# A change to a kernel

A Trainium2 kernel in raw Bass. Each change is traced through the code before it is run; then its result is given, and at the end why.

## The kernel

This version passes the check below. Parts that the changes do not touch are left out, as marked.

~~~python
from contextlib import ExitStack
import numpy as np
import concourse.bass as bass
from concourse import mybir
ALU = mybir.AluOpType
ACT = mybir.ActivationFunctionType
AX = mybir.AxisListType
F32 = mybir.dt.float32
F32R = mybir.dt.float32r
U32 = mybir.dt.uint32
I32 = mybir.dt.int32
P = 128
D = 256
KC = D // P
NSEQ, SEQ = 4, 256
T = NSEQ * SEQ
NB = T // P
HALF = 512
NH = T // HALF
EPS = 1e-5
HEADS, GROUPS, HD = 16, 4, 16
# ... lines 22 to 33 left out
DI, DS, DCONV, DTR = 512, 16, 4, 128
DB = DI // P
# ... lines 36 to 38 left out
FI = 688
FB = [(m * P, min(P, FI - m * P)) for m in range((FI + P - 1) // P)]
LUT = 16
LUTW = KC * FI * 2 + len(FB) * D
# ... lines 43 to 45 left out
class Core:
    def __init__(self, nc, ctx):
        self.nc, self.ctx, self.used, self.at, self.size = nc, ctx, [], {}, {}
    def sem(self, name):
        self.used.append(self.nc.alloc_semaphore(name=name))
        return self.used[-1]
# ... lines 52 to 62 left out
    def sb(self, ctx, name, shape, dt=F32):
        made = ctx.enter_context(self.nc.sbuf_tensor(name, shape, dt))
        self.size[made.name] = 4 * int(np.prod(shape[1:]))
        self.at[made.name] = self.nc.sbuf_base - self.size[made.name]
        return made
    def over(self, name, shape, under, dt=F32, skip=0):
        assert skip + np.prod(shape[1:]) * 4 <= self.size[under.name] and self.size[under.name] % 32 == 0
        return self.nc.alloc_sbuf_tensor_at(name, shape, dt, offset=self.at[under.name] + skip)
# ... lines 71 to 74 left out
        return under, self.nc.alloc_sbuf_tensor_at(over, over_shape, F32R, offset=self.nc.sbuf_base - size)
    def ps(self, ctx, name, shape):
        return ctx.enter_context(self.nc.psum_tensor(name, shape, F32))
def seq_view(ap, seg, lo):
    return ap.rearrange("p (b s) -> p b s", s=seg)[:, :, lo:lo + SEQ]
def constants(c, g):
    nc = c.nc
    s_set, s_const = c.sem("s_set"), c.sem("s_const")
    with nc.Block() as block:
        @block.gpsimd
        def _(e):
# ... lines 86 to 92 left out
            e.affine_select(out=g.ident[:, :], in_=g.ident[:, :], compare_op=ALU.not_equal, fill=1.0,
                            base=0, pattern=[[-1, P]], channel_multiplier=1).then_inc(s_const, 1)
            e.affine_select(out=g.gmask[:, :], in_=g.gmask[:, :], compare_op=ALU.is_ge, fill=0.0,
                            base=0, pattern=[[-HD, 8]], channel_multiplier=1).then_inc(s_set, 1)
            e.wait_ge(s_set, 3)
# ... lines 98 to 104 stand in the diff
    s_stat, s_aggr, s_var, s_sd, s_r, s_xn, s_tp, s_ev, s_hi, s_lo = map(
        sem, "stat aggr var sd r xn tp ev hi lo".split())
    with ExitStack() as ctx:
        taken = stats is not None
        stats = stats if taken else c.sb(ctx, name + "_stats", [P, NB, 6])
        mv = c.sb(ctx, name + "_mv", [P, NB, 2])
        sm = c.sb(ctx, name + "_sm", [P, 5, NB])
# ... lines 112 to 118 stand in the diff
                if beside:
                    beside()
            @block.vector
            def _(e):
                for n in range(NB) if not taken else ():
                    if loads:
                        e.wait_ge(loads[n // 2], 16)
                    e.bn_stats(stats[:, n, :], src[:, n, :]).then_inc(s_stat, 1)
# ... lines 127 to 149 left out
                for k in range(KC):
                    if lo is not None:
                        e.wait_ge(s_hi, k + 1)
                        e.tensor_tensor(lo[:, k, :], ps[:, k, :], hi[:, k, :].bitcast(F32),
                                        ALU.subtract).then_inc(s_lo, 1)
            @block.scalar
            def _(e):
                e.wait_ge(s_var, 1)
                e.activation(sd, var, ACT.Sqrt).then_inc(s_sd, 1)
                for k in range(KC):
                    if k in vector_copies:
                        continue
# ... lines 162 to 172 stand in the diff
            @block.tensor
            def _(e):
                for k in range(KC):
                    for n in range(NB):
                        e.wait_ge(s_xn, n + 1)
                        e.transpose(ps[:, k, n * P:(n + 1) * P], xn[:, n, k * P:(k + 1) * P],
                                    g.ident[:, :]).then_inc(s_tp, 1)
def attention(c, g, wt, beside):
    nc = c.nc
    sem = c.sem
    s_q, s_k, s_v, s_qh, s_ql, s_kf, s_kh, s_kl, s_ke, s_kd, s_ve, s_km, s_xb = map(
        sem, [f"at_{n}" for n in "q k v qh ql kf kh kl ke kd ve km xb".split()])
    s_vz, s_bn = c.sem("at_vz"), c.sem("at_bn")
    s_vc, s_pn = c.counters("at_", "vc pn", nc.gpsimd)
    s_sc, s_pt, s_pv, s_op = c.counters("at_", "sc pt pv op", nc.tensor)
    s_mx, s_pe, s_ri, s_x = c.counters("at_", "mx pe ri x", nc.vector)
    s_ex, s_oe, s_qc = c.counters("at_", "ex oe qc", nc.scalar)
    NP = 4
    U = QB * HJ
    SCORES, NORMAL, TURN, VALUES, PROJECT, RESIDUAL = 3, 4, 5, 6, 7, 8
    with ExitStack() as ctx:
# ... lines 194 to 207 left out
                def _(e):
                    beside()
# ... lines 210 to 229 left out
                def _(e):
                    e.tensor_tensor(m2[:, :], g.gmask[:, 0:GROUPS], g.gmask[:, GROUPS:], ALU.add).then_inc(s_km, 1)
                    e.wait_ge(wt.at_in, wt.at_n)
                    e.tensor_tensor(g.x[:, :, :], g.x[:, :, :],
                                    wt.bout[:, :].unsqueeze(1).broadcast_to([P, NB, D]), ALU.add).then_inc(s_xb, 1)
                @block.vector
                def _(e):
                    e.wait_ge(s_k, 1)
                    e.tensor_scalar(kf[:, :], kps[:, :], wt.bk[:, 0:1], 1.0 / HD, ALU.add, ALU.mult).then_inc(s_kf, 1)
                    e.wait_ge(s_kh, 1)
                    e.tensor_tensor(klf[:, :], kf[:, :], khf[:, :].bitcast(F32), ALU.subtract).then_inc(s_kl, 1)
                    e.wait_ge(s_kl, 1)
                    e.wait_ge(s_km, 1)
                    for i in range(GROUPS):
                        e.tensor_scalar(kl[:, i, :], klf[:, :], m2[:, i:i + 1], None, ALU.mult).then_inc(s_kd, 1)
                        e.wait_ge(s_qh, i + 1)
                        e.scalar_tensor_tensor(qs[KV:P, i, :], qps[i % 2][KV:P, :], wt.bq2[KV:P, i:i + 1],
                                               qs[KV:P, i, :].bitcast(F32), ALU.add, ALU.subtract).then_inc(s_ql, 1)
                    e.wait_ge(s_v, 1)
                    e.tensor_tensor(v[:, :, :], vps[:, :, :],
                                    wt.bv[:, :].unsqueeze(1).broadcast_to([P, NB, KV]), ALU.add).then_inc(s_ve, 1)
                @block.scalar
                def _(e):
                    e.wait_ge(s_kf, 1)
                    e.activation(khf[:, :], kf[:, :], ACT.Copy).then_inc(s_kh, 1)
                    e.wait_ge(s_km, 1)
                    for j in range(HJ):
                        e.wait_ge(s_q, j + 1)
                        e.activation(qs[:, j, :], qps[j % 2][:, :], ACT.Identity,
                                     bias=wt.bq2[:, j:j + 1]).then_inc(s_qh, 1)
                        e.wait_ge(s_kh, 1)
                        e.activation(kh[:, j, :], khf[:, :].bitcast(F32), ACT.Copy,
                                     scale=m2[:, j:j + 1]).then_inc(s_ke, 1)
# ... lines 263 to 269 left out
        ri = c.sb(ctx, "ri", [P, U, GROUPS])
# ... lines 271 to 292 left out
        with nc.Block() as block:
# ... lines 294 to 326 left out
                def turn(n, u, s):
                    e.wait_ge(s_pn, START + n + 1)
                    e.wait_ge(s_pe, START + n)
                    for kb in range(QB):
                        for gg in range(GROUPS):
                            mm = e.transpose(tps[:, kb, gg, :], prob[:, u % NP, gg, kb * P:(kb + 1) * P],
                                             g.ident[:, :])
                    mm.then_inc(s_pt, 1)
# ... lines 335 to 369 left out
                def inverse(n, u, s):
                    e.wait_ge(s_ex, START + n + 1)
                    e.reciprocal(ri[:, u, :], rs[:, u, :]).then_inc(s_ri, 1)
# ... lines 373 to 393 left out
            def _(e):
# ... lines 395 to 400 left out
                def exps(n, u, s):
                    e.wait_ge(s_mx, START + n + 1)
                    e.wait_ge(s_pt, START + n - (NP - 1))
                    for gg in range(GROUPS):
                        a = e.activation(prob[:, u % NP, gg, :], sps[:, u % 2, gg, :], ACT.Exp,
                                         bias=mx[:, u, gg:gg + 1],
# ... lines 407 to 421 left out
def routing(c, g, dram, wt, ex):
    nc = c.nc
    ex.lut_in, ex.cw_out = c.sem("ex_lut_in"), c.sem("ex_cw_out")
    s_lg, s_le, s_m8, s_ix, s_if, s_eq, s_mk, s_sh, s_ex, s_me, s_sm, s_rc, s_cw, s_pr, s_tp, s_te = map(
        c.sem, [f"rt_{n}" for n in "lg le m8 ix if eq mk sh ex me sm rc cw pr tp te".split()])
    with ExitStack() as ctx:
# ... lines 428 to 431 left out
        eq = c.sb(ctx, "eq", [P, NB, TOPK, NEXP])
        mask = c.sb(ctx, "mask", [P, NB, NEXP])
# ... lines 434 to 439 stand in the diff
            @block.sync
            def _(e):
                e.dma_start(ex.wr[:, 0, :], dram["moe_w"][0, :, :]).then_inc(ex.s_w[0], 16)
                e.dma_start(ex.lut_i[:, 0:LUTW], dram["lut_idx"]).then_inc(ex.lut_in, 16)
                e.wait_ge(s_te, 1)
                e.dma_start(dram["cw"], ex.cwT[:, :]).then_inc(ex.cw_out, 16)
            @block.tensor
            def _(e):
                e.wait_ge(wt.late_in, wt.late_n)
                for n in range(NB):
                    for k in range(KC):
# ... lines 451 to 456 stand in the diff
                    mm = e.transpose(tps[:, n * P:(n + 1) * P], cw[:, n, :], g.ident[:, :])
                mm.then_inc(s_tp, 1)
            @block.vector
            def _(e):
# ... lines 461 to 482 left out
                e.tensor_tensor(mask[:, :, :], mask[:, :, :], xp[:, :, :], ALU.mult).then_inc(s_me, 1)
                e.wait_ge(s_me, 1)
                e.tensor_reduce(sm[:, 0, :], mask[:, :, :], AX.X, ALU.add).then_inc(s_sm, 1)
# ... lines 486 to 488 left out
                e.tensor_tensor(cw[:, :, 0:NEXP], mask[:, :, :], sm[:, 1, :].unsqueeze(2)
                                .broadcast_to([P, NB, NEXP]), ALU.mult).then_inc(s_cw, 1)
                e.wait_ge(s_cw, 1)
                pair = cw[:, :, 0:NEXP].rearrange("p n (c a) -> p n c a", a=2)
# ... lines 493 to 509 stand in the diff
def expert_buffers(c, ctx):
    ex = Shared()
    ex.s_w = [c.sem(f"ex_w{k}") for k in range(MOE_K)]
    ex.s_z = c.sem("ex_z")
    ex.s_wh, = c.counters("ex_", "wh", c.nc.scalar)
    ex.s_wl, = c.counters("ex_", "wl", c.nc.vector)
    ex.wr = c.sb(ctx, "wr", [P, MOE_K, MOE_WN])
    ex.wh, ex.wl = (c.sb(ctx, n, [P, MOE_K, MOE_WN], F32R) for n in ("wh", "wl"))
    ex.ah, ex.al = (c.sb(ctx, n, [P, 3, T], F32R) for n in ("ah", "al"))
# ... lines 519 to 529 left out
def experts(c, g, dram, xh, xl, ex):
    nc = c.nc
    wr, wh, wl, ah, al, s_w, s_wh, s_wl = ex.wr, ex.wh, ex.wl, ex.ah, ex.al, ex.s_w, ex.s_wh, ex.s_wl
    ZA, ZW, split_high, split_low = ex.ZA, ex.ZW, ex.split_high, ex.split_low
    s_c = [c.sem(f"ex_c{k}") for k in range(MOE_K)]
    s_g, s_u, s_d = c.counters("ex_", "g u d", nc.tensor)
    s_tc, s_a, s_le, s_al = c.counters("ex_", "tc a le al", nc.vector)
    s_si, s_ah = c.counters("ex_", "si ah", nc.scalar)
# ... lines 538 to 540 left out
    with ExitStack() as ctx:
        cwb = c.sb(ctx, "cwb", [P, 3, T])
        si = c.sb(ctx, "si", [P, 3, T])
# ... lines 544 to 574 left out
            def _(e):
                with e.Fori(0, MOE_IT) as j:
                    for k in range(K):
                        n, s = j * K + k, ESLOT[k]
                        e.wait_ge(s_d, START + n)
                        split_high(e, (k + 1) % K, j * 16 + (16 if k < K - 1 else 32))
                        e.wait_ge(s_g, START + n + 1)
                        e.activation(gps[:, :], gps[:, :], ACT.Silu).then_inc(s_si, 1)
                        e.wait_ge(s_d, START + n + 1)
                        e.wait_ge(s_a, START + n + 1)
                        e.activation(ah[:, s, :], ups[:, :], ACT.Copy).then_inc(s_ah, 1)
                e.wait_ge(s_d, START + LAST + 2)
                e.activation(yT[:, 0, :], yps[:, 0, :], ACT.Copy).then_inc(s_ye, 1)
# ... lines 588 to 618 left out
            def _(e):
                with e.Fori(0, MOE_IT) as j:
                    for k in range(K):
                        n, s = j * K + k, ESLOT[k]
                        for q in range(2):
                            e.wait_ge(s_le, START + n * 2 + q + 1)
                            e.wait_ge(s_la, START + n * 2 + q)
                            part = g.lutw[:, k * LCH:(k + 1) * LCH]
                            e.tensor_tensor(part, part, lt[:, q, :], ALU.add).then_inc(s_la, 1)
# ... lines 628 to 666 left out
NSEG = 4
# ... lines 668 to 676 left out
NEVER = 10 ** 6
WPARTS = [slice(i * D, (i + 1) * D) for i in range(2 * DI // D)]
class Side:
    def __init__(self, program):
        self.program, self.due = program, -1
    def advance(self, step):
        while self.due <= step:
            self.due = next(self.program, NEVER)
    def finish(self):
        self.advance(NEVER - 1)
# ... lines 687 to 714 left out
    w.count = 6 * 16
# ... lines 716 to 720 left out
def mamba(c, g, dram, wt, ws, acc, hh, hl, sc):
    nc = c.nc
# ... lines 723 to 729 stand in the diff
    s_rb, s_rc = ([sem(f"row_{n}{i}") for i in range(ROWS)] for n in "bc")
    s_da, s_ub, s_sc, s_hv, s_hp, s_av, s_ap, s_sk, s_g, s_om, s_oa = map(
        sem, "da ub sc hv hp av ap sk g om oa".split())
    xi, sz, dt, u, raw, e1 = sc.xi, sc.sz, sc.dt, sc.u, sc.raw, sc.e1
    RB, RC, uB, hS, hV, hP = sc.RB, sc.RC, sc.uB, sc.hS, sc.hV, sc.hP
    with ExitStack() as ctx:
        ya = [c.ps(ctx, f"ya{i}", [P, HALF]) for i in range(2)]
# ... lines 737 to 742 stand in the diff
        def in_rows(e, k, m, to, done):
            terms = [(wp, x, q) for q in range(KC) for wp, x in ((sc.wh, hh), (sc.wh, hl), (sc.wl, hh))]
            for i, (wp, x, q) in enumerate(terms):
                if i == 3:
                    yield
                mm = e.matmul(to[:, :], wp[:, q, m * P:(m + 1) * P], x[:, q, half_of(k)], start=i == 0,
                              stop=i == len(terms) - 1)
            mm.then_inc(done, 1)
# ... lines 751 to 831 left out
        def out_tensor(e, k, t0):
            w = ws[k // 2]
            e.wait_ge(s_g, DB * (k + 1))
            e.wait_ge(s_u, DB * min(k + 2, NSEG))
            e.wait_ge(s_dtc, DB * min(k + 2, NSEG))
            for m in range(KC):
                if k + m:
                    e.wait_ge(s_oa, KC * k + m)
                for q in range(DB):
                    mm = e.matmul(S2[:, :], w.out[:, q, m * P:(m + 1) * P], sz[:, k % 2, q, :], start=q == 0,
                                  stop=q == DB - 1)
# ... lines 843 to 852 stand in the diff
            yield from project_tensor(e, k)
            yield 26
            if k == 1:
                yield from gate_tensor(e, k, [26, 28, 30, 32])
            else:
                yield from out_tensor(e, k - 2, 26)
# ... lines 859 to 1021 left out
        def split_vector(e):
            for i, p in enumerate(WPARTS):
                yield 59 + 2 * i
                e.wait_ge(s_wp, i + 1)
                e.wait_ge(s_wh, len(WPARTS) + i + 1)
                e.tensor_tensor(sc.wl[:, :, p], S0[:, :].rearrange("p (k n) -> p k n", k=KC),
                                sc.wh[:, :, p].bitcast(F32), ALU.subtract).then_inc(s_wl, 1)
        def out_vector(e, k, t0):
# ... lines 1030 to 1036 stand in the diff
            e.tensor_tensor(DTB[d][:, :], DTB[d][:, :], u[:, k % 2, d, :], ALU.add).then_inc(s_dt, 1)
            e.wait_ge(s_dt, DB * k + d + 1)
            e.tensor_tensor(u[:, k % 2, d, :], DTB[d][:, :], xi[:, k % 2, d, :], ALU.mult).then_inc(s_u, 1)
# ... lines 1040 to 1055 left out
        with nc.Block() as block:
            @block.sync
            def _(e):
# ... lines 1059 to 1061 left out
                for i in range(rows + BEHIND):
# ... lines 1063 to 1069 left out
                    if r >= 0:
                        if r >= ROWS:
                            e.wait_ge(s_hv, vector_steps(2 * (r - ROWS) + 2))
                            e.wait_ge(s_hp, pool_steps(2 * (r - ROWS) + 2))
# ... lines 1074 to 1079 stand in the diff
                e.wait_ge(ws[0].ready, ws[0].count)
                for m in range(DB):
                    for t in range(DCONV):
                        e.tensor_scalar(sc.dg[:, m, t, :], g.ident[:, :], ws[0].cvw[:, m, t:t + 1], None,
                                        ALU.mult).then_inc(s_dg, 1)
                for w in ws:
                    e.wait_ge(w.ready, w.count)
                    for d in range(DB):
                        e.tensor_scalar(w.dD[:, d, :], g.ident[:, :], w.Dv[:, d:d + 1], None,
                                        ALU.mult).then_inc(s_dd, 1)
# ... lines 1090 to 1113 left out
            def _(e):
                for h in range(NH):
                    for m in range(KC):
                        e.wait_ge(s_in, KC * h + m + 1)
                        hs = half_of(h)
                        e.activation(acc[:, m, hs], INB[h][m][:, :], ACT.Gelu,
                                     bias=wt.b_in[:, m:m + 1]).then_inc(s_h, 1)
# ... lines 1121 to 1162 left out
                def low(k):
                    for i, p in enumerate(WPARTS):
                        e.wait_ge(s_wh, i + 1)
                        e.tensor_tensor(sc.wl[:, :, p], sc.win[:, :, p], sc.wh[:, :, p].bitcast(F32),
                                        ALU.subtract).then_inc(s_wl, 1)
# ... lines 1168 to 1220 left out
            def _(e):
                def add(n, at, done):
                    return e.matmul(ya[n % 2][:, :], g.ident[:, :], at, start=False, stop=False,
                                    skip_group_check=True).then_inc(done, 1)
# ... lines 1225 to 1237 left out
                for pair in range(STEPS // PSTEP):
# ... lines 1239 to 1243 left out
                    for i, n in enumerate(summed(pair)):
# ... lines 1245 to 1251 left out
                        if on_pool(n):
                            k = pool_steps(n)
                            e.wait_ge(s_hp, k + 1)
                            add(n, hP[:, k % PBUF, :], s_ap)
                        else:
                            k = vector_steps(n)
                            e.wait_ge(s_hv, k + 1)
                            add(n, hV[:, k % CBUF, :], s_av)
# ... lines 1260 to 1399 stand in the diff
    pass
def build(nc, dram, out):
    with ExitStack() as ctx:
        c = Core(nc, ctx)
        g = Shared()
        g.x = c.sb(ctx, "x", [P, NB, D])
        g.feat = c.sb(ctx, "feat", [P, KC, T])
        g.lutw = c.sb(ctx, "lutw", [P, MOE_K * LCH])
        g.ident = c.sb(ctx, "ident", [P, P])
# ... lines 1409 to 1414 left out
        wt = Shared()
        chunks = lambda name: dram[name].rearrange("(k p) n -> p k n", p=P)
        wt.gate, wt.w_in, wt.w_out = (c.sb(ctx, n, [P, KC, w]) for n, w in
                                      (("gate", NEXP), ("w_in", D), ("w_out", D)))
        wt.b_in, wt.b_out = c.sb(ctx, "b_in", [P, KC]), c.sb(ctx, "b_out", [P, D])
        wt.ln = c.sb(ctx, "ln_gb", [P, 2, KC])
        s_x = [c.kept(f"x_in{q}") for q in range(NB // 2)]
        g.stats = c.sb(ctx, "x_stats", [P, NB, 6])
        wt.at_in, wt.late_in = c.kept("at_in"), c.kept("late_in")
        at = ctx.enter_context(ExitStack())
        wt.wq2, wt.wk2, wt.wv = (c.sb(at, n, [P, KC, w]) for n, w in (
            ("wq2", HJ * P), ("wk2", P), ("wv", KV)))
        wt.wout = c.sb(at, "wout", [P, HJ, D])
        wt.bq2, wt.bk, wt.bv, wt.bout = (c.sb(at, n, [P, w]) for n, w in (
            ("bq2", HJ), ("bk", 1), ("bv", KV), ("bout", D)))
# ... lines 1430 to 1458 left out
        with ExitStack() as moe:
            g.lut_f = c.sb(moe, "lut_f", [P, MOE_K * LCH])
            xh = c.sb(moe, "xh", [P, KC, T], F32R)
            xl = c.sb(moe, "xl", [P, KC, T], F32R)
            layernorm(c, g, "ln2", g.x, g.feat, hi=xh, lo=xl, stats=g.stats)
            ex = expert_buffers(c, moe)
            ex.lut_i = g.lut_f.bitcast(I32)
# ... lines 1466 to 1473 stand in the diff
                w.cvw, w.cvb = c.sb(mm, dr + "_cvw", [P, DB, DCONV]), c.sb(mm, dr + "_cvb", [P, DB])
                w.dtb = c.sb(mm, dr + "_dtb", [P, DB])
                w.out, w.dD = c.sb(mm, dr + "_w_o", [P, DB, D]), c.sb(mm, dr + "_dD", [P, DB, P])
            sc.wh = c.sb(mm, "wh_in", [P, KC, 2 * DI], F32R)
            sc.win, sc.wl = c.sb_twice(mm, "win", [P, KC, 2 * DI], "wl_in", [P, KC, 2 * DI])
# ... lines 1479 to 1481 left out
            sc.xi, sc.sz, sc.dt, sc.u = (c.sb(mm, n, [P, 2, DB, HALF]) for n in ("xi", "sz", "dt", "u"))
# ... lines 1483 to 1487 left out
            sc.bcr = c.over("bcr", [2 * DS, HALF], g.feat, skip=12 * HALF)
# ... lines 1489 to 1491 left out
                dt_weights(nc.sync, dram, "fm", sc)
            layernorm(c, g, "ln3", g.x, g.feat, xn=c.over("ln3_xn", [P, NB, D], sc.u), beside=first_weights)
# ... lines 1494 to 1508 stand in the diff
    from concourse.bass_utils import run_bass_kernel_spmd
    f = {k: np.asarray(v) for k, v in inputs.items()}
    def columns(v):
        return v.reshape(-1, P).T
    def by_hidden(gate, up, down, count):
        rows = count * P
        flat = [w.transpose(1, 0, 2).reshape(KC, P, count, P).transpose(2, 1, 0, 3).reshape(count, P, KC * P)
# ... lines 1516 to 1528 left out
    down = np.zeros((len(FB) * P, D), f["L1_ffn_down_idx"].dtype)
    down[:FI] = f["L1_ffn_down_idx"].T
    down = down.reshape(len(FB), P, D).transpose(1, 0, 2).reshape(P, len(FB) * D)
# ... lines 1532 to 1558 left out
~~~

## The check

Each version is built for the chip and then run in the instruction-level simulator with its race detector on. The run must end, and the outputs must be finite and agree with the reference within bounds. A version can fail by a data race, a semaphore race, a deadlock, NaN or inf, wrong values, a read of memory that it has not written, or a refusal by the build. The simulator fills memory that was never written with NaN and refuses most reads of bytes that still belong to an earlier tile. The race detector takes semaphore waits and drains, with what follows from them, as order. Queue order serves between TensorE's matmuls and transposes, except in the row-tile case below; on another engine it does not order a compute instruction's write after an earlier compute instruction's read, whatever the distance. It also counts as data races, when nothing orders them, two engines on one PSUM bank and 32-partition quadrant, reads included; two matmuls from different row tiles of one tiling mode into one bank and quadrant; and two Pool instructions in which different Q7 cores both read or both write the same 16 partitions, the cores being counted from each operand's start partition. A wait on an engine's compute instruction covers its earlier compute instructions. Most reads of SBUF or PSUM bytes last written under another tensor's name are refused, padding included.

## Change 1, to the kernel above

~~~diff
--- before.py
+++ after.py
@@ -98,7 +98,7 @@
             e.affine_select(out=g.gmask[:, :], in_=g.gmask[:, :], compare_op=ALU.is_ge, fill=0.0,
                             base=HD - 1, pattern=[[HD, 8]], channel_multiplier=-1).then_inc(s_const, 1)
             e.wait_ge(s_const, 4)
-def layernorm(c, g, name, src, feat=None, gamma=None, beta=None, hi=None, lo=None, loads=None, stats=None,
+def layernorm(c, g, name, src, feat=None, hi=None, lo=None, loads=None, stats=None,
               beside=None, xn=None):
     nc = c.nc
     sem = lambda n: c.sem(f"{name}_{n}")
@@ -112,7 +112,7 @@
         xn = c.sb(ctx, name + "_xn", [P, NB, D]) if xn is None else xn
         ps = c.ps(ctx, name + "_ps", [P, KC, T])
         var, sd, r, q = (sm[:, i, :] for i in range(4))
-        vector_copies = [1] if gamma is None and hi is None else []
+        vector_copies = [1] if hi is None else []
         with nc.Block() as block:
             @block.sync
             def _(e):
@@ -162,11 +162,8 @@
                     e.wait_ge(s_tp, NB * (k + 1))
                     if hi is not None:
                         e.activation(hi[:, k, :], ps[:, k, :], ACT.Copy).then_inc(s_hi, 1)
-                    elif gamma is None:
+                    else:
                         e.activation(feat[:, k, :], ps[:, k, :], ACT.Copy).then_inc(s_ev, 1)
-                    else:
-                        e.activation(feat[:, k, :], ps[:, k, :], ACT.Identity, bias=beta[:, k:k + 1],
-                                     scale=gamma[:, k:k + 1]).then_inc(s_ev, 1)
                 for k in range(KC) if hi is not None and feat is not None else ():
                     e.wait_ge(s_lo, k + 1)
                     e.activation(feat[:, k, :], ps[:, k, :], ACT.Copy).then_inc(s_ev, 1)
@@ -434,6 +431,9 @@
         xp = c.sb(ctx, "xp", [P, NB, NEXP])
         sm = c.sb(ctx, "rsm", [P, 2, NB])
         cw = c.sb(ctx, "cw", [P, NB, NCW])
+        gw, mean, off = c.sb(ctx, "gw", [P, KC, D]), c.sb(ctx, "mean", [P, P]), c.sb(ctx, "off", [P, KC, P])
+        wps = c.ps(ctx, "wps", [P, 2, D])
+        s_1d, s_gw, s_of, s_wp, s_wo = map(c.sem, [f"rt_{n}" for n in "1d gw of wp wo".split()])
         lps = c.ps(ctx, "lps", [P, NB, NEXP])
         tps = c.ps(ctx, "ctps", [NCW, T])
         with nc.Block() as block:
@@ -451,6 +451,14 @@
                         mm = e.matmul(lps[:, n, :], g.feat[:, k, n * P:(n + 1) * P], wt.gate[:, k, :],
                                       start=k == 0, stop=k == KC - 1)
                 mm.then_inc(s_lg, 1)
+                e.wait_ge(s_gw, KC)
+                e.wait_ge(s_1d, 1)
+                for k in range(KC):
+                    e.matmul(wps[:, 0, :], mean[:, :], gw[:, k, :], start=k == 0, stop=k == KC - 1)
+                e.wait_ge(s_of, KC)
+                for k in range(KC):
+                    mm = e.matmul(wps[:, 1, :], off[:, k, :], wt.w_out[:, k, :], start=k == 0, stop=k == KC - 1)
+                mm.then_inc(s_wp, 1)
                 e.wait_ge(s_cw, 1)
                 e.wait_ge(s_pr, 2)
                 for n in range(NB):
@@ -493,17 +501,29 @@
                 e.tensor_tensor(cw[:, :, NEXP:NCW], pair[:, :, :, 0], pair[:, :, :, 1], ALU.add).then_inc(s_pr, 1)
                 e.wait_ge(s_pr, 1)
                 e.tensor_scalar(cw[:, :, NEXP:NCW], cw[:, :, NEXP:NCW], SMALL, None, ALU.mult).then_inc(s_pr, 1)
+                e.wait_ge(s_wp, 1)
+                e.tensor_tensor(wt.w_out[:, :, :], gw[:, :, :], wps[:, 0:1, :].broadcast_to([P, KC, D]),
+                                ALU.subtract).then_inc(s_wo, 1)
+                e.scalar_tensor_tensor(wt.b_out[:, :], wps[:, 1, :], float(D), wt.b_out[:, :], ALU.mult,
+                                       ALU.add).then_inc(s_wo, 1)
                 e.wait_ge(s_tp, 1)
                 e.tensor_copy(ex.cwT[:, :], tps[:, :]).then_inc(s_te, 1)
                 ex.split_low(e, 0, 1)
             @block.gpsimd
             def _(e):
+                e.memset(mean[:, :], 1.0 / D).then_inc(s_1d, 1)
                 for zero in (ex.ah[:, ex.ZA, :], ex.al[:, ex.ZA, :], ex.wh[:, ex.ZW, :], ex.wl[:, ex.ZW, :]):
                     e.memset(zero.bitcast(F32), 0.0).then_inc(ex.s_z, 1)
                 e.memset(g.lutw[:, :], 0.0).then_inc(ex.s_z, 1)
                 e.memset(g.lut_f[:, LUTW:], 0.0).then_inc(ex.s_z, 1)
             @block.scalar
             def _(e):
+                e.wait_ge(wt.late_in, wt.late_n)
+                for k in range(KC):
+                    e.activation(gw[:, k, :], wt.w_out[:, k, :], ACT.Identity, scale=wt.ln[:, 0, k:k + 1]).then_inc(s_gw, 1)
+                e.wait_ge(s_1d, 1)
+                for k in range(KC):
+                    e.activation(off[:, k, :], mean[:, :], ACT.Identity, scale=wt.ln[:, 1, k:k + 1]).then_inc(s_of, 1)
                 ex.split_high(e, 0, 16)
                 e.wait_ge(s_sh, 1)
                 e.activation(xp[:, :, :], xp[:, :, :], ACT.Exp).then_inc(s_ex, 1)
@@ -723,7 +743,7 @@
     sem = lambda n: c.sem("mb_" + n)
     by_seq = lambda ap: ap.rearrange("p (b s) -> p b s", s=SEQ)
     s_in, s_h, s_hh, s_hl, s_wp, s_wh, s_wl = map(sem, "in h hh hl wp wh wl".split())
-    s_pad, s_A, s_dd, s_dg = map(sem, "pad A dd dg".split())
+    s_pad, s_A, s_dd, s_dg, s_res = map(sem, "pad A dd dg res".split())
     s_x, s_raw, s_c, s_cv, s_z, s_zc, s_xi, s_sz = map(sem, "x raw c cv z zc xi sz".split())
     s_xb, s_bcc, s_bc, s_xl, s_lr, s_dm, s_ab, s_e1, s_ln, s_mx, s_dt, s_dtc, s_u = map(
         sem, "xb bcc bc xl lr dm ab e1 ln mx dt dtc u".split())
@@ -737,6 +757,7 @@
         da = [c.ps(ctx, f"da{i}", [P, HALF]) for i in range(DABUF)]
         S0, S1, S2 = (c.ps(ctx, f"side{i}", [P, HALF]) for i in range(3))
         DTB = [S2, S0, S1, S2]
+        LB = [S2, S0]
         INB = [[S0, S1], [S2, da[0]]]
         half_of = lambda seg: slice(seg % 2 * HALF, (seg % 2 + 1) * HALF)
         GZ = [[ya[0], ya[1], da[1], da[2]], [S0, S2, S0, S2], [S0, S1, S0, S1], [S0, S1, S0, S1]]
@@ -843,10 +864,30 @@
                     if q == DB - 1:
                         mm.then_inc(s_om, 1)
                     yield t0 + DB * m + q + 1
+        def last_out_tensor(e):
+            k = NSEG - 1
+            w = ws[k // 2]
+            yield 46
+            e.wait_ge(s_g, DB * k + 2)
+            e.wait_ge(s_oa, KC * k)
+            for m in range(KC):
+                for q in range(2):
+                    e.matmul(LB[m][:, :], w.out[:, q, m * P:(m + 1) * P], sz[:, k % 2, q, :], start=q == 0, stop=False,
+                             skip_group_check=True)
+                    yield 47 + 2 * m + q
+            yield NEVER - 1
+            for q in range(2, DB):
+                e.wait_ge(s_g, DB * k + q + 1)
+                for m in range(KC):
+                    mm = e.matmul(LB[m][:, :], w.out[:, q, m * P:(m + 1) * P], sz[:, k % 2, q, :], start=False,
+                                  stop=q == DB - 1, skip_group_check=True)
+                    if q == DB - 1:
+                        mm.then_inc(s_om, 1)
         def side_tensor(e, seg):
             if seg == NSEG - 1:
                 yield 26
                 yield from out_tensor(e, seg - 1, 26)
+                yield from last_out_tensor(e)
                 return
             k = seg + 1
             yield 2
@@ -1030,7 +1071,8 @@
             for m in range(KC):
                 yield t0 + DB * m
                 e.wait_ge(s_om, KC * k + m + 1)
-                e.tensor_tensor(acc[:, m, half_of(k)], S2[:, :], acc[:, m, half_of(k)], ALU.add).then_inc(s_oa, 1)
+                from_bank = LB[m] if k == NSEG - 1 else S2
+                e.tensor_tensor(acc[:, m, half_of(k)], from_bank[:, :], acc[:, m, half_of(k)], ALU.add).then_inc(s_oa, 1)
         def softplus(e, k, d):
             e.wait_ge(s_ln, DB * k + d + 1)
             e.wait_ge(s_mx, DB * k + d + 1)
@@ -1074,6 +1116,8 @@
                         e.dma_start(RC[:, r % ROWS, :], row(r, DS)).then_inc(s_rc[r % ROWS], 16)
             @block.gpsimd
             def _(e):
+                e.tensor_tensor(g.x[:, :, :], g.x[:, :, :], wt.b_out[:, :].unsqueeze(1).broadcast_to([P, NB, D]),
+                                ALU.add).then_inc(s_res, 1)
                 e.memset(raw[:, :, :, 0:PADC], 0.0).then_inc(s_pad, 1)
                 e.memset(raw[:, :, :, PADC + SEQ:], 0.0).then_inc(s_pad, 1)
                 e.memset(sc.zero[:, :], 0.0).then_inc(s_pad, 1)
@@ -1260,140 +1304,237 @@
                         side.advance(pair % 2 * PSTEP + i)
                     if pair % 2:
                         side.finish()
-                Side(out_tensor(e, NSEG - 1, 0)).finish()
-def to_tokens(c, g, name, feat, tok):
+def finish(c, g, out, wt, acc):
     nc = c.nc
-    s_t, s_e = c.sem(name + "_t"), c.sem(name + "_e")
+    sem = lambda n: c.sem("fo_" + n)
+    s_t, s_z, s_bs, s_ag, s_va, s_ln, s_r, s_nw, s_x, s_xn, s_tp, s_hi, s_lo = map(
+        sem, "t z bs ag va ln r nw x xn tp hi lo".split())
+    s_lh, s_ll, s_g, s_u, s_si, s_a, s_ah, s_al, s_y, s_xo, s_o = map(
+        sem, "lh ll g u si a ah al y xo o".split())
+    M, HB = len(FB), NB // NH
+    tables = [(h, m) for h in range(NH) for m in range(M)]
+    parts = [slice(0, KC * FI), slice(KC * FI, 2 * KC * FI), slice(2 * KC * FI, LUTW)]
+    def views(w):
+        return (w[:, parts[0]].rearrange("p (k n) -> p k n", k=KC), w[:, parts[1]].rearrange("p (k n) -> p k n", k=KC),
+                w[:, parts[2]].rearrange("p (m n) -> p m n", m=M))
     with ExitStack() as ctx:
-        ps = c.ps(ctx, name + "_ps", [P, NB, D])
+        lh, ll = (c.sb(ctx, n, [P, LUTW], F32R) for n in ("lut_h", "lut_l"))
+        (gh, uh, dh), (gl, ul, dl) = views(lh), views(ll)
+        xh, xl = (c.sb(ctx, n, [P, KC, T], F32R) for n in ("ff_xh", "ff_xl"))
+        xn = c.sb(ctx, "ff_xn", [P, NB, D])
+        st, mv = c.sb(ctx, "fo_st", [P, 2, NB, 6]), c.sb(ctx, "fo_mv", [P, 2, NB, 2])
+        va, ri, qq = (c.sb(ctx, n, [P, 2, NB]) for n in ("fo_va", "fo_ri", "fo_qq"))
+        si, a = c.sb(ctx, "ff_si", [P, 2, HALF]), c.sb(ctx, "ff_a", [P, 2, HALF])
+        ah, al = (c.sb(ctx, n, [P, M, T], F32R) for n in ("ff_ah", "ff_al"))
+        pt = [c.ps(ctx, f"fo_t{h}", [P, HB, D]) for h in range(NH)]
+        pz = [c.ps(ctx, f"fo_z{h}", [P, HB, D]) for h in range(NH)]
+        flat = lambda ap: ap[:, :, :].rearrange("p n d -> p (n d)")
+        turned = [flat(p).rearrange("p (k t) -> p k t", k=KC) for p in pt]
+        gate_up = [[flat(p)[:, i * HALF:(i + 1) * HALF] for i in range(2)] for p in (pz[0], pt[0])]
+        down = [pz[1], pt[1]]
+        blocks = lambda h: slice(h * HB, (h + 1) * HB)
+        half_of = lambda h: slice(h * HALF, (h + 1) * HALF)
         with nc.Block() as block:
             @block.tensor
             def _(e):
-                for n in range(NB):
+                def turn(h):
                     for k in range(KC):
-                        mm = e.transpose(ps[:, n, k * P:(k + 1) * P], feat[:, k, n * P:(n + 1) * P], g.ident[:, :])
+                        for n in range(HB):
+                            e.wait_ge(s_xn, h * HB + n + 1)
+                            mm = e.transpose(turned[h][:, k, n * P:(n + 1) * P], xn[:, h * HB + n, k * P:(k + 1) * P],
+                                             g.ident[:, :])
+                        mm.then_inc(s_tp, 1)
+                def gates(i):
+                    h, m = tables[i]
+                    o, r = FB[m]
+                    if m == 0:
+                        e.wait_ge(s_lo, KC * (h + 1))
+                    if i >= 2:
+                        e.wait_ge(s_a, i - 1)
+                    for j, (wh, wl, sem) in enumerate(((gh, gl, s_g), (uh, ul, s_u))):
+                        terms = [(w, x, k) for w, x in ((wh, xh), (wh, xl), (wl, xh)) for k in range(KC)]
+                        for t, (w, x, k) in enumerate(terms):
+                            if i == 0 and t == 2 * KC:
+                                e.wait_ge(s_ll, j + 1)
+                            mm = e.matmul(gate_up[i % 2][j][0:r, :], w[:, k, o:o + r], x[:, k, half_of(h)],
+                                          start=t == 0, stop=t == len(terms) - 1)
+                        mm.then_inc(sem, 1)
+                def down_half(h):
+                    if h == 0:
+                        e.wait_ge(s_x, NB)
+                        e.wait_ge(s_ll, len(parts))
+                    for odd in range(2):
+                        for some in (range(M - 1), range(M - 1, M)):
+                            for n in range(odd, HB, 2):
+                                for m in some:
+                                    if n == 0:
+                                        e.wait_ge(s_al, h * M + m + 1)
+                                    r = FB[m][1]
+                                    at = slice((h * HB + n) * P, (h * HB + n + 1) * P)
+                                    for i, (x, w) in enumerate(((ah, dh), (ah, dl), (al, dh))):
+                                        mm = e.matmul(down[h][:, n, :], x[0:r, m, at], w[0:r, m, :],
+                                                      start=m + i == 0, stop=m == M - 1 and i == 2)
+                                if m == M - 1:
+                                    mm.then_inc(s_y, 1)
+                for h in range(NH):
+                    for n in range(HB):
+                        at = slice((h * HB + n) * P, (h * HB + n + 1) * P)
+                        for k in range(KC):
+                            mm = e.transpose(pt[h][:, n, k * P:(k + 1) * P], acc[:, k, at], g.ident[:, :])
                     mm.then_inc(s_t, 1)
+                    for n in range(HB):
+                        at = slice((h * HB + n) * P, (h * HB + n + 1) * P)
+                        for k in range(KC):
+                            mm = e.matmul(pz[h][:, n, :], acc[:, k, at], wt.w_out[:, k, :], start=k == 0, stop=k == KC - 1)
+                    mm.then_inc(s_z, 1)
+                turn(0)
+                for i in range(len(tables)):
+                    gates(i)
+                    if i == 3:
+                        turn(1)
+                    if i == M + 1:
+                        down_half(0)
+                down_half(1)
+            @block.vector
+            def _(e):
+                def variance(l, h, count, done):
+                    e.wait_ge(s_bs, count)
+                    for n in range(h * HB, (h + 1) * HB):
+                        e.bn_aggr(mv[:, l, n, :], st[:, l, n, :]).then_inc(s_ag, 1)
+                    e.wait_ge(s_ag, done * HB)
+                    e.tensor_scalar(va[:, l, blocks(h)], mv[:, l, blocks(h), 1], EPS, None, ALU.add).then_inc(s_va, 1)
+                def inverse(l, h, count):
+                    v, r, q = (x[:, l, blocks(h)] for x in (va, ri, qq))
+                    e.wait_ge(s_r, count)
+                    e.tensor_tensor(q, r, r, ALU.mult).then_inc(s_nw, 1)
+                    e.wait_ge(s_nw, 4 * count - 3)
+                    e.tensor_tensor(q, q, v, ALU.mult).then_inc(s_nw, 1)
+                    e.wait_ge(s_nw, 4 * count - 2)
+                    e.tensor_scalar(q, q, -0.5, 1.5, ALU.mult, ALU.add).then_inc(s_nw, 1)
+                    e.wait_ge(s_nw, 4 * count - 1)
+                    e.tensor_tensor(r, r, q, ALU.mult).then_inc(s_nw, 1)
+                    e.wait_ge(s_nw, 4 * count)
+                def sums_stats(h):
+                    e.wait_ge(s_t, h + 1)
+                    for n in range(HB):
+                        e.bn_stats(st[:, 0, h * HB + n, :], pt[h][:, n, :]).then_inc(s_bs, 1)
+                def output(h):
+                    e.wait_ge(s_z, h + 1)
+                    for n in range(HB):
+                        b = h * HB + n
+                        e.scalar_tensor_tensor(g.x[:, b, :], pz[h][:, n, :], ri[:, 0, b:b + 1], g.x[:, b, :],
+                                               ALU.mult, ALU.add).then_inc(s_x, 1)
+                        e.wait_ge(s_x, b + 1)
+                        e.bn_stats(st[:, 1, b, :], g.x[:, b, :]).then_inc(s_bs, 1)
+                def normal(h):
+                    for b in range(h * HB, (h + 1) * HB):
+                        e.tensor_scalar(xn[:, b, :], g.x[:, b, :], mv[:, 1, b, 0:1], ri[:, 1, b:b + 1],
+                                        ALU.subtract, ALU.mult).then_inc(s_xn, 1)
+                def low_x(h):
+                    for k in range(KC):
+                        e.wait_ge(s_hi, h * KC + k + 1)
+                        e.tensor_tensor(xl[:, k, half_of(h)], turned[h][:, k, :], xh[:, k, half_of(h)].bitcast(F32),
+                                        ALU.subtract).then_inc(s_lo, 1)
+                def act(i):
+                    r = FB[tables[i][1]][1]
+                    e.wait_ge(s_si, i + 1)
+                    e.wait_ge(s_u, i + 1)
+                    if i >= 2:
+                        e.wait_ge(s_al, i - 1)
+                    e.tensor_tensor(a[0:r, i % 2, :], gate_up[i % 2][1][0:r, :], si[0:r, i % 2, :],
+                                    ALU.mult).then_inc(s_a, 1)
+                def low(i):
+                    h, m = tables[i]
+                    r = FB[m][1]
+                    e.wait_ge(s_ah, i + 1)
+                    e.tensor_tensor(al[0:r, m, half_of(h)], a[0:r, i % 2, :], ah[0:r, m, half_of(h)].bitcast(F32),
+                                    ALU.subtract).then_inc(s_al, 1)
+                def result(h):
+                    for j, n in enumerate((0, 2, 1, 3)):
+                        b = h * HB + n
+                        e.wait_ge(s_y, h * HB + j + 1)
+                        e.tensor_tensor(g.x[:, b, :], down[h][:, n, :], g.x[:, b, :], ALU.add).then_inc(s_xo, 1)
+                sums_stats(0)
+                variance(0, 0, HB, 1)
+                sums_stats(1)
+                inverse(0, 0, 1)
+                output(0)
+                variance(1, 0, 3 * HB, 2)
+                variance(0, 1, 3 * HB, 3)
+                inverse(1, 0, 2)
+                normal(0)
+                inverse(0, 1, 3)
+                low_x(0)
+                output(1)
+                variance(1, 1, 4 * HB, 4)
+                act(0)
+                act(1)
+                low(0)
+                inverse(1, 1, 4)
+                normal(1)
+                for i in range(2, len(tables)):
+                    act(i)
+                    low(i - 1)
+                    if i == 3:
+                        low_x(1)
+                    if i == M + 3:
+                        result(0)
+                low(len(tables) - 1)
+                result(1)
             @block.scalar
             def _(e):
-                for q in range(2):
-                    e.wait_ge(s_t, 4 * (q + 1))
-                    e.activation(tok[:, 4 * q:4 * q + 4, :], ps[:, 4 * q:4 * q + 4, :], ACT.Copy).then_inc(s_e, 1)
-def mamba_output(c, g, wt, lh, ll):
-    nc = c.nc
-    s_mm, s_b, s_x, s_bn, s_lh, s_ll = map(c.sem, [f"mo_{n}" for n in "mm b x bn lh ll".split()])
-    parts = [slice(q * LUTW // 4, (q + 1) * LUTW // 4) for q in range(4)]
-    w, b = wt.w_out, wt.b_out
-    with ExitStack() as ctx:
-        ps = c.ps(ctx, "mo_ps", [P, NB, D])
-        with nc.Block() as block:
-            @block.tensor
-            def _(e):
-                for n in range(NB):
+                def table_high(i):
+                    e.activation(lh[:, parts[i]], g.lutw[:, parts[i]], ACT.Copy).then_inc(s_lh, 1)
+                def inverse(l, h, count):
+                    v, r = va[:, l, blocks(h)], ri[:, l, blocks(h)]
+                    e.wait_ge(s_va, count)
+                    e.activation(r, v, ACT.Ln).then_inc(s_ln, 1)
+                    e.wait_ge(s_ln, count)
+                    e.activation(r, r, ACT.Exp, scale=-0.5).then_inc(s_r, 1)
+                def high_x(h):
                     for k in range(KC):
-                        mm = e.matmul(ps[:, n, :], g.feat[:, k, n * P:(n + 1) * P], w[:, k, :],
-                                      start=k == 0, stop=k == KC - 1)
-                    if n % 2:
-                        mm.then_inc(s_mm, 1)
+                        e.wait_ge(s_tp, h * KC + k + 1)
+                        e.activation(xh[:, k, half_of(h)], turned[h][:, k, :], ACT.Copy).then_inc(s_hi, 1)
+                def silu(i):
+                    r = FB[tables[i][1]][1]
+                    e.wait_ge(s_g, i + 1)
+                    if i >= 2:
+                        e.wait_ge(s_a, i - 1)
+                    e.activation(si[0:r, i % 2, :], gate_up[i % 2][0][0:r, :], ACT.Silu).then_inc(s_si, 1)
+                def high(i):
+                    h, m = tables[i]
+                    r = FB[m][1]
+                    e.wait_ge(s_a, i + 1)
+                    e.activation(ah[0:r, m, half_of(h)], a[0:r, i % 2, :], ACT.Copy).then_inc(s_ah, 1)
+                e.preload_act_table_set("natural_log_exp_and_others")
+                table_high(0)
+                inverse(0, 0, 1)
+                table_high(1)
+                inverse(1, 0, 2)
+                inverse(0, 1, 3)
+                high_x(0)
+                table_high(2)
+                silu(0)
+                silu(1)
+                high(0)
+                e.preload_act_table_set("natural_log_exp_and_others")
+                inverse(1, 1, 4)
+                for i in range(2, len(tables)):
+                    silu(i)
+                    high(i - 1)
+                    if i == 3:
+                        high_x(1)
+                high(len(tables) - 1)
             @block.gpsimd
-            def _(e):
-                e.tensor_tensor(g.x[:, :, :], g.x[:, :, :], b[:, :].unsqueeze(1).broadcast_to([P, NB, D]),
-                                ALU.add).then_inc(s_b, 1)
-            @block.scalar
-            def _(e):
-                for p in parts:
-                    e.activation(lh[:, p], g.lutw[:, p], ACT.Copy).then_inc(s_lh, 1)
-            @block.vector
             def _(e):
                 for i, p in enumerate(parts):
                     e.wait_ge(s_lh, i + 1)
                     e.tensor_tensor(ll[:, p], g.lutw[:, p], lh[:, p].bitcast(F32), ALU.subtract).then_inc(s_ll, 1)
-                e.wait_ge(s_b, 1)
-                for n in range(NB):
-                    e.wait_ge(s_mm, n // 2 + 1)
-                    e.tensor_tensor(g.x[:, n, :], ps[:, n, :], g.x[:, n, :], ALU.add).then_inc(s_x, 1)
-                    e.wait_ge(s_x, n + 1)
-                    e.bn_stats(g.stats[:, n, :], g.x[:, n, :]).then_inc(s_bn, 1)
-def table_ffn(c, g, out, lh, ll, xh, xl):
-    nc = c.nc
-    s_g, s_u, s_si, s_a, s_ah, s_al, s_y, s_x, s_o = map(c.sem, [f"ff_{n}" for n in "g u si a ah al y x o".split()])
-    M = len(FB)
-    def views(w):
-        return (w[:, 0:KC * FI].rearrange("p (k n) -> p k n", k=KC),
-                w[:, KC * FI:2 * KC * FI].rearrange("p (k n) -> p k n", k=KC),
-                w[:, 2 * KC * FI:LUTW].rearrange("p (m n) -> p m n", m=M))
-    (gh, uh, dh), (gl, ul, dl) = views(lh), views(ll)
-    with ExitStack() as ctx:
-        si = c.sb(ctx, "ff_si", [P, 2, T])
-        a = c.sb(ctx, "ff_a", [P, 2, T])
-        ah = c.sb(ctx, "ff_ah", [P, M, T], F32R)
-        al = c.sb(ctx, "ff_al", [P, M, T], F32R)
-        ps = [c.ps(ctx, f"ff_p{i}", [P, T]) for i in range(4)]
-        def low(e, m):
-            r = FB[m][1]
-            e.wait_ge(s_ah, m + 1)
-            e.tensor_tensor(al[0:r, m, :], a[0:r, m % 2, :], ah[0:r, m, :].bitcast(F32),
-                            ALU.subtract).then_inc(s_al, 1)
-        with nc.Block() as block:
-            @block.tensor
-            def _(e):
-                for m, (o, r) in enumerate(FB):
-                    for wh, wl, b, sem in ((gh, gl, 2 * (m % 2), s_g), (uh, ul, 2 * (m % 2) + 1, s_u)):
-                        if m >= 2:
-                            e.wait_ge(s_a, m - 1)
-                        for h in range(NH):
-                            terms = [(w, x, k) for k in range(KC) for w, x in ((wh, xh), (wh, xl), (wl, xh))]
-                            for i, (w, x, k) in enumerate(terms):
-                                mm = e.matmul(ps[b][0:r, h * HALF:(h + 1) * HALF], w[:, k, o:o + r],
-                                              x[:, k, h * HALF:(h + 1) * HALF], start=i == 0, stop=i == len(terms) - 1)
-                        mm.then_inc(sem, 1)
-                e.wait_ge(s_a, M - 1)
-                for odd in range(2):
-                    for some in (range(M - 1), range(M - 1, M)):
-                        for n in range(odd, NB, 2):
-                            for m in some:
-                                if n == 0:
-                                    e.wait_ge(s_al, m + 1)
-                                r = FB[m][1]
-                                for i, (x, w) in enumerate(((ah, dh), (ah, dl), (al, dh))):
-                                    mm = e.matmul(ps[n // 4][:, (n % 4) * D:(n % 4 + 1) * D],
-                                                  x[0:r, m, n * P:(n + 1) * P], w[0:r, m, :],
-                                                  start=m + i == 0, stop=m == M - 1 and i == 2)
-                            if odd and m == M - 1:
-                                mm.then_inc(s_y, 1)
-            @block.scalar
-            def _(e):
-                def high(m):
-                    r = FB[m][1]
-                    e.wait_ge(s_a, m + 1)
-                    e.activation(ah[0:r, m, :], a[0:r, m % 2, :], ACT.Copy).then_inc(s_ah, 1)
-                for m, (o, r) in enumerate(FB):
-                    e.wait_ge(s_g, m + 1)
-                    if m >= 2:
-                        e.wait_ge(s_a, m - 1)
-                    e.activation(si[0:r, m % 2, :], ps[2 * (m % 2)][0:r, :], ACT.Silu).then_inc(s_si, 1)
-                    if m:
-                        high(m - 1)
-                high(M - 1)
-            @block.vector
-            def _(e):
-                for m, (o, r) in enumerate(FB):
-                    e.wait_ge(s_si, m + 1)
-                    e.wait_ge(s_u, m + 1)
-                    if m >= 2:
-                        e.wait_ge(s_al, m - 1)
-                    e.tensor_tensor(a[0:r, m % 2, :], ps[2 * (m % 2) + 1][0:r, :], si[0:r, m % 2, :],
-                                    ALU.mult).then_inc(s_a, 1)
-                    if m:
-                        low(e, m - 1)
-                low(e, M - 1)
-                for n in range(NB):
-                    e.wait_ge(s_y, n // 2 + 1)
-                    e.tensor_tensor(g.x[:, n, :], ps[n // 4][:, (n % 4) * D:(n % 4 + 1) * D], g.x[:, n, :],
-                                    ALU.add).then_inc(s_x, 1)
             @block.sync
             def _(e):
-                for n in range(NB):
-                    e.wait_ge(s_x, n + 1)
+                for i in range(NB):
+                    n = i // HB * HB + (0, 2, 1, 3)[i % HB]
+                    e.wait_ge(s_xo, i + 1)
                     e.dma_start(out[n * P:(n + 1) * P, :], g.x[:, n, :]).then_inc(s_o, 16)
                 e.wait_ge(s_o, NB * 16)
 class Shared:
@@ -1466,8 +1607,8 @@
             routing(c, g, dram, wt, ex)
             experts(c, g, dram, xh, xl, ex)
         c.recycle()
+        acc = c.sb(ctx, "acc", [P, KC, T])
         with ExitStack() as mm:
-            acc = c.sb(mm, "acc", [P, KC, T])
             wf, wb, sc = Shared(), Shared(), Shared()
             for w, dr in ((wf, "fm"), (wb, "bm")):
                 w.A, w.Dv = c.sb(mm, dr + "_A", [P, DB, DS]), c.sb(mm, dr + "_Dv", [P, DB])
@@ -1494,15 +1635,7 @@
             with ExitStack() as banks:
                 hh, hl = (c.sb(banks, n, [P, KC, T], F32R) for n in ("hh", "hl"))
                 mamba(c, g, dram, wt, [wf, wb], acc, hh, hl, sc)
-            rt = c.over("r_tok", [P, NB, D], sc.xi)
-            to_tokens(c, g, "rt_tok", acc, rt)
-            layernorm(c, g, "lnm", rt, g.feat, gamma=wt.ln[:, 0, :], beta=wt.ln[:, 1, :])
-        with ExitStack() as ffn:
-            lh, ll = (c.sb(ffn, n, [P, LUTW], F32R) for n in ("lut_h", "lut_l"))
-            xh, xl = (c.sb(ffn, n, [P, KC, T], F32R) for n in ("ff_xh", "ff_xl"))
-            mamba_output(c, g, wt, lh, ll)
-            layernorm(c, g, "ln4", g.x, hi=xh, lo=xl, stats=g.stats)
-            table_ffn(c, g, out, lh, ll, xh, xl)
+        finish(c, g, out, wt, acc)
 def kernel(**inputs):
     import numpy as np
     import concourse.bacc as bacc
~~~

### Trace

1. Inventory, in diff order.
- `layernorm` loses `gamma`/`beta`. `vector_copies` depends on `hi` only.
- `routing` gains SBUF `gw`, `mean`, `off`, PSUM `wps` and five semaphores. TensorE makes two products; VectorE rewrites `wt.w_out` and `wt.b_out`; Pool sets `mean`; ScalarE makes `gw` and `off`.
- `mamba` gains `s_res`, `LB = [S2, S0]` and `last_out_tensor`. `out_vector` reads `LB[m]` for the last segment, and Pool adds `b_out` to `g.x`.
- `to_tokens`, `mamba_output` and `table_ffn` go. `finish` comes, with PSUM `pt` and `pz` and 24 semaphores.
- `acc` moves to the outer context, and the tail of `build` calls `finish`.

2. `layernorm`. No remaining visible call passes gamma or beta. ln2 passes `hi`, so `vector_copies` is `[]`. ln3 passes neither, so it stays `[1]`. Nothing changes.

3. Routing algebra. `mean` is 1/256, so `mean.T @ gw` gives each column's channel average of gamma*W, and `gw - average` is the centred weight. `off` is beta/256 in every column. The second product times `float(D)` is beta·W, added to `b_out`. With later scaling by 1/sd this equals the old normalisation and projection.

4. Routing order. ScalarE reads `w_out` after `late_in`. TensorE waits `s_gw` 2, `s_1d` 1 and `s_of` 2, reads `w_out`, then increments `s_wp`. VectorE overwrites `w_out` and `b_out` after `s_wp` 1, so ScalarE's reads are covered through TensorE's wait. `wps` is 2*256*4 = 2048 bytes, one bank. Its second start clears only written bits of a finished group. Each VectorE instruction has one PSUM input. Banks: `wps` 1, `lps` 1, `ctps` 2. Which loads `late_n` counts is left out.

5. `mamba`'s Pool add. It reads `b_out` and `g.x`, whose last writers are in earlier blocks. Block boundaries also carried `g.stats` from `mamba_output` to ln4 without an explicit wait. Nothing else printed in the mamba block touches `g.x`.

6. `last_out_tensor`, k = 3. After `out_tensor(e, 2, 26)` it yields 46, waits `s_g` 14 and `s_oa` 6. Both earlier adds from S2 are then done. It opens m = 0 in S2 and m = 1 in S0 with q = 0, 1. At `side.finish()` it resumes, since NEVER - 1 is not above the finish step. q = 2 waits `s_g` 15 and q = 3 waits 16. `s_om` becomes 7 for S2 and 8 for S0, which are the counts `out_vector` waits. The adds between go to `ya`, other banks, so no start flag clears these partial sums. S0's previous users are `GZ[3]` and the dt bank. Their evacuation is in left-out lines; `out_tensor` has waited `s_u` 16 and `s_dtc` 16. Where VectorE issues g for d = 0, 1 relative to step 46 is left out also.

7. Space in `finish`. `pt` and `pz` are four tensors of 4*256*4 = 4096 bytes, two banks each: exactly 8. SBUF: two tables 34304, xh/xl 16384, xn 8192, si/a 8192, ah/al 49152, acc 8192, plus x, feat, lutw and weights near 40 KiB. About 165 KB, far from the limit.

8. Front of `finish`. `s_t` 1 precedes the stats of `pt[0]` while TensorE goes on to `pz[0]`, `pt[1]`, `pz[1]`. Statistics counts run 4, 8, 12, 16, and the variance waits 4, 12, 12, 16 fit. `s_va` order is (0,0), (1,0), (0,1), (1,1), the same as ScalarE's inverses. `s_nw` reaches 4 per inverse. `turn(0)` rewrites `pt[0]` after `s_xn`, which covers the stats on VectorE. `turned[h][:, k]` is one bank per k, and ScalarE on k = 1 meets VectorE on k = 0 in another bank.

9. Gates. i = 0 uses `pz[0]`, read last by `output(0)`. i = 1 uses `pt[0]`, read last by `low_x(0)`. Both are behind `s_lo` 2. i = 2 waits `s_a` 1, which follows `s_si` 1. i = 6 waits `s_lo` 4. Gate and up parts are in separate banks. No circular wait: VectorE's `inverse(1, 1, 4)` needs ScalarE after `high(0)`, which needs only `s_a` 1.

10. Down projection banks. `down[h][:, n, :]` starts at byte n*1024, so n = 0, 1 share the first bank and n = 2, 3 the second. Order: n = 0, 2 with m = 0..4, then n = 0, 2 with m = 5, then n = 1, 3 likewise. The increment is now
`if m == M - 1:` / `mm.then_inc(s_y, 1)`
once per n, so `s_y` counts n = 0, 2, 1, 3. The old code had `if odd and m == M - 1`, giving a count only once both halves of a bank were written. Can VectorE now read n = 0 while TensorE writes n = 1?

11. Half 0. `result(0)` comes at i = M + 3 = 9, after `act(9)` waits `s_u` 10. TensorE issues `gates(9)` after `down_half(0)`, which stands behind i = 7. Matmuls complete in program order, so all of `pz[1]` is written before the read. This half is ordered.

12. Half 1. `down_half(1)` is TensorE's last work. VectorE runs `low(11)`, then `result(1)`: j = 0, n = 0, `e.wait_ge(s_y, 5)`, and reads `down[1][:, 0, :]`, the first bank of `pt[1]`. `s_y` 5 fires on n = 0 with m = 5. TensorE then has three matmuls of n = 2, and next `odd = 1`, n = 1, m = 0: a write into that same first bank, all quadrants. TensorE's only wait inside is `if n == 0: e.wait_ge(s_al, ...)`, which does not apply to n = 1. Nothing waits on `s_xo` on TensorE. The VectorE read and the 18 matmuls of n = 1 are therefore unordered in one bank and quadrant. The Trainium skill's PSUM page says a TensorE write and a VectorE access at disjoint columns of one bank still collide. j = 1, n = 2 has the same conflict with n = 3 in the second bank.

13. The remaining place, output DMA: i = 0..7 follows `s_xo` with blocks 0, 2, 1, 3, 4, 6, 5, 7, matching `result`. Values would be right apart from the collision.

14. Weighing. The algebra, counts and space hold. The unseen lines of step 6 leave small doubt about a stall or race in mamba. The fault of step 12 follows from printed lines on every schedule, since no wait separates the two accesses and they share a bank. The expected failure is a PSUM bank conflict between VectorE's `result(1)` and TensorE's `down_half(1)`.

Verdict before the run: it fails with a data race (chance of passing: 5 in 100).

### Result

The version failed with a data race.

~~~text
PsumBankConflict: PSUM bank conflict (core 0): DVE READ(fo_t1) and the earlier PE WRITE(fo_t1) both use PSUM bank 2, partitions 0-31, and nothing orders them: the earlier instruction is PE instruction #3195 and engine DVE is only synchronized with PE instructions through #3177.
Prior Instruction I-8354 :  PE Matmult out=[dt.float32@fo_t1_set+256:[[1024, 128], [1, 256]]] in=[dt.float32r@lut_h_set+3776:[[4288, 128], [1, 256]], dt.float32r@ff_al_set+4736:[[6144, 128], [1, 128]]] start_tensor_calc=False stop_tensor_calc=False tile_size=(128, 128) tile_position=(0, 0) 
Current Instruction I-8573 : DVE TensorTensor wait:S[fo_y]>=5 out=[dt.float32@x_set+1024:[[2048, 128], [1, 256]]] in=[dt.float32@fo_t1_set:[[1024, 128], [1, 256]], dt.float32@x_set+1024:[[2048, 128], [1, 256]]] op=AluOpType.add  update:S[fo_xo]++1
~~~

## Trying a fix

Step 12 found it. `s_y` 5 marks n = 0 of half 1, while the earlier write at `fo_t1_set+256` is n = 1: `ff_al_set+4736` and `lut_h_set+3776` give m = 4. The read of a bank must wait for its odd n, so count 3 or 4 of each half.

~~~diff
--- before.py
+++ after.py
@@ -1451,7 +1451,7 @@
                                     ALU.subtract).then_inc(s_al, 1)
                 def result(h):
-                    for j, n in enumerate((0, 2, 1, 3)):
+                    for n in range(HB):
                         b = h * HB + n
-                        e.wait_ge(s_y, h * HB + j + 1)
+                        e.wait_ge(s_y, h * HB + HB // 2 + n // 2 + 1)
                         e.tensor_tensor(g.x[:, b, :], down[h][:, n, :], g.x[:, b, :], ALU.add).then_inc(s_xo, 1)
                 sums_stats(0)
@@ -1533,7 +1533,6 @@
             @block.sync
             def _(e):
-                for i in range(NB):
-                    n = i // HB * HB + (0, 2, 1, 3)[i % HB]
-                    e.wait_ge(s_xo, i + 1)
+                for n in range(NB):
+                    e.wait_ge(s_xo, n + 1)
                     e.dma_start(out[n * P:(n + 1) * P, :], g.x[:, n, :]).then_inc(s_o, 16)
                 e.wait_ge(s_o, NB * 16)
~~~

TensorE increments `s_y` in the order n = 0, 2, 1, 3. Blocks 0 and 1 now wait for count 3 and blocks 2 and 3 for count 4, so each bank is read after its last matmul; what TensorE still writes after count 3 lies in the other bank. The counts stay at most 4 and 8, so no wait starves. `result` and the output DMA both go in ascending blocks. A fault hidden behind this one, or wrong values, is the remaining risk, and it is small. Chance of passing: 91 in 100.

The patched version passed the check.

The pass confirms that waiting for a bank's odd block orders the read in the simulator; the patched version was not run on a chip. It cures the fault. The per-block increments stay, but reading and storing in the order 0, 2, 1, 3 is given up, as is a wait met at an even block. In half 0 the new counts add no order, since `act(9)` already follows `down_half(0)`. The two hunks were not tested apart.

## Why change 1 failed

The check and its message give the rule: two engines on one PSUM bank and quadrant need an order, even at disjoint columns. Before the change, `table_ffn` supplied it with `if odd and m == M - 1:` and `e.wait_ge(s_y, n // 2 + 1)`, so neither block of a bank was read before its odd one was done.

On a chip. It would be harmed if the two overlap: the skill's PSUM page measured collisions at disjoint columns, with error 1004 and wrong reads (not run for this kernel).

The trace in hindsight. Step 12 decided it, with step 10 supplying the bank map and the moved increment; both hold. Step 11 holds too: half 0 was ordered without the count. Step 4's `lps` 1 rests on a width, `NEXP`, that is not printed. Step 7's "near 40 KiB" is an estimate, and step 6 left the order around `S0` to unseen lines. The patched version keeps `last_out_tensor`, the routing algebra and the buffers of `finish`, and it passed, so those doubts are settled for the check. The same conflict on the second bank, n = 2 against n = 3, was not reported; the patch removes it as well.

To carry over. When a change signals matmul results one block at a time, check whether TensorE can still have a block to write in the same PSUM bank and quadrant once the reader's wait has passed; disjoint columns do not separate the two accesses.
